# A change to a kernel

A Trainium2 kernel in Tile for eight cores. Each change is traced through the code before it is run; then its result is given, and at the end why.

## The inputs

From the reference program:

~~~python
kernel_name = 'mk_macaron_d1_jaxref_r8_68ff08'
_drawn_inputs = setup_float32
def setup_float32(seed: int=0):
    np.random.seed(seed)
    _w = jnp.asarray
    def _L0_attn_setup():
        import jax, jax.numpy as jnp
        import numpy as np
        D_MODEL = 128
        N_HEADS = 16
        D_K = D_MODEL // N_HEADS
        THETA = 10000.0
        def _rope(x, pos):
            half = D_K // 2
            inv_freq = THETA ** (-jnp.arange(0, half, dtype=jnp.float32) * 2.0 / D_K)
            ang = pos[:, None].astype(jnp.float32) * inv_freq[None, :]
            cos, sin = (jnp.cos(ang), jnp.sin(ang))
            x1, x2 = (x[..., 0::2], x[..., 1::2])
            r1 = x1 * cos - x2 * sin
            r2 = x1 * sin + x2 * cos
            out = jnp.stack([r1, r2], axis=-1).reshape(x.shape)
            return out
        key = jax.random.key(0)
        ks = jax.random.split(key, 5)
        b, s = (4, 256)
        sc = 1.0 / np.sqrt(D_MODEL)
        return {'x': jax.random.normal(ks[0], (b, s, D_MODEL), dtype=jnp.float32), 'Wq': jax.random.normal(ks[1], (D_MODEL, D_MODEL), dtype=jnp.float32) * sc, 'Wk': jax.random.normal(ks[2], (D_MODEL, D_MODEL), dtype=jnp.float32) * sc, 'Wv': jax.random.normal(ks[3], (D_MODEL, D_MODEL), dtype=jnp.float32) * sc, 'Wo': jax.random.normal(ks[4], (D_MODEL, D_MODEL), dtype=jnp.float32) * sc}
    _L0_attn_in = _L0_attn_setup()
    def _L0_ffn_setup():
        import jax, jax.numpy as jnp
        import numpy as np
        B, S, D, F, E = (4, 256, 128, 512, 8)
        LN_EPS = 1e-05
        key = jax.random.key(0)
        ks = jax.random.split(key, 6)
        sc = 0.02
        return {'x': jax.random.normal(ks[0], (B, S, D), dtype=jnp.float32), 'Wr': jax.random.normal(ks[1], (D, E), dtype=jnp.float32) * sc, 'br': jnp.zeros((E,), jnp.float32), 'ln_g': jnp.ones((D,), jnp.float32), 'ln_b': jnp.zeros((D,), jnp.float32), 'W1': jax.random.normal(ks[2], (E, D, F), dtype=jnp.float32) * sc, 'b1': jnp.zeros((E, F), jnp.float32), 'W2': jax.random.normal(ks[3], (E, F, D), dtype=jnp.float32) * sc, 'b2': jnp.zeros((E, D), jnp.float32)}
    _L0_ffn_in = _L0_ffn_setup()
    _d = {'L0_attn_x': _L0_attn_in['x'], 'L0_attn_Wq': _L0_attn_in['Wq'], 'L0_attn_Wk': _L0_attn_in['Wk'], 'L0_attn_Wv': _L0_attn_in['Wv'], 'L0_attn_Wo': _L0_attn_in['Wo'], 'L0_ffn_Wr': _L0_ffn_in['Wr'], 'L0_ffn_br': _L0_ffn_in['br'], 'L0_ffn_ln_g': _L0_ffn_in['ln_g'], 'L0_ffn_ln_b': _L0_ffn_in['ln_b'], 'L0_ffn_W1': _L0_ffn_in['W1'], 'L0_ffn_b1': _L0_ffn_in['b1'], 'L0_ffn_W2': _L0_ffn_in['W2'], 'L0_ffn_b2': _L0_ffn_in['b2']}
    _x0 = _d['L0_attn_x']
    _d['L0_attn_x'] = jax.random.normal(jax.random.fold_in(jax.random.key(0), 1), (4, 1024, 128), dtype=_x0.dtype)
    del _x0
    return _d
def setup_float32(seed=0):
    import zlib
    import numpy as np
    out = dict(_drawn_inputs(seed))
    spreads = {'L0_ffn_br': (0.0, 0.381),
     'L0_ffn_ln_g': (1.0, 0.6),
     'L0_ffn_ln_b': (0.0, 0.8),
     'L0_ffn_b1': (0.0, 0.8),
     'L0_ffn_b2': (0.0, 0.452)}
    factors = {'L0_ffn_Wr': 2.753, 'L0_ffn_W1': 4.869, 'L0_ffn_W2': 3.81}
    for name, (base, spread) in spreads.items():
        noise = np.random.default_rng([zlib.crc32(name.encode()), seed]).standard_normal(out[name].shape)
        drawn = base * np.exp(spread * noise) if base else spread * noise
        out[name] = jnp.asarray(drawn.astype(out[name].dtype))
    for name, factor in factors.items():
        out[name] = (out[name] * factor).astype(out[name].dtype)
    return out
def setup_inputs():
    return {k: jnp.asarray(v).astype(jnp.bfloat16) for k, v in setup_float32(0).items()}
~~~

## The kernel

This version passes the check below. Parts that the changes do not touch are left out, as marked.

~~~python
import numpy as np
import ml_dtypes
import concourse.bass as bass
import concourse.tile as tile
from concourse import mybir
from concourse.replica_groups import get_cc_xor_peer_info
BF = mybir.dt.bfloat16
F32 = mybir.dt.float32
I32 = mybir.dt.int32
A = mybir.AluOpType
F = mybir.ActivationFunctionType
X = mybir.AxisListType.X
# ... lines 13 to 17 left out
SCALE = 1.0 / float(np.sqrt(8.0))
SAFE = 75.0
def input_shard_spec():
    return {"L0_attn_x": (("core_a", "core_b"), None, None)}
def _tables():
# ... lines 23 to 26 left out
    cf = np.concatenate([ident, ident - 1.0 / 128.0, desc, hblk], axis=1)
    m16 = np.repeat(hblk[:, :, None], 64, axis=2).reshape(128, 1024)
    cb = np.concatenate([ident, m16, hblk @ hblk.T], axis=1).astype(ml_dtypes.bfloat16)
# ... lines 30 to 44 left out
    return cf, cb, sel, core.astype(ml_dtypes.bfloat16)
# ... lines 46 to 52 left out
    live = []
# ... lines 54 to 86 left out
def kernel(tc, ins, outs):
    nc = tc.nc
    out = outs[0]
    x_in = ins["L0_attn_x"]
# ... lines 91 to 95 left out
    PS = bass.MemoryType.PSUM
    with (
        tc.tile_pool(name="const", bufs=1) as cp,
        tc.tile_pool(name="work", bufs=2) as wp,
        tc.tile_pool(name="pp", bufs=12) as ppool,
        tc.tile_pool(name="psS", bufs=2, space=PS) as psS,
        tc.tile_pool(name="psO", bufs=1, space=PS) as psO,
        tc.tile_pool(name="psM", bufs=3, space=PS) as psM,
    ):
# ... lines 105 to 114 left out
        nc.scalar.dma_start(out=wr_b[:], in_=ins["L0_ffn_Wr"][:, :])
        cf = cp.tile([128, 280], F32, name="cf")
        nc.scalar.dma_start(out=cf[:], in_=cf_d[:, :])
        warm2 = cp.tile([128, 1], F32, name="warm2")
        nc.scalar.activation(warm2[:], warm[:], F.Exp)
# ... lines 120 to 122 left out
        nc.gpsimd.dma_start(out=gb_b[:, 0:1], in_=ins["L0_ffn_ln_g"][:].rearrange("(p o) -> p o", o=1))
        nc.gpsimd.dma_start(out=gb_b[:, 1:2], in_=ins["L0_ffn_ln_b"][:].rearrange("(p o) -> p o", o=1))
        br_b = cp.tile([128, 8], BF, name="br_b")
        nc.gpsimd.dma_start(out=br_b[:], in_=ins["L0_ffn_br"][:].partition_broadcast(128))
        nc.gpsimd.dma_start(out=sel[0:8, :], in_=sel_d[:, :])
        b1r = cp.tile([128, 512], BF, name="b1r")
        nc.gpsimd.memset(b1r[:], 0.0)
        b2r = cp.tile([8, 128], BF, name="b2r")
        dum = cp.tile([128, 512], BF, name="dum")
# ... lines 132 to 146 stand in the diff
            )
        ct = cp.tile([128, 1088], BF, name="ct")
        nc.sync.dma_start(out=ct[:], in_=core_d[bass.ds(cpar, 1), :, :].rearrange("o p f -> (o p) f"))
        nc.sync.dma_start(out=cb[:, 128:1280], in_=cb_d[:, 128:1280])
        identf = cf[:, 0:128]
        cmat = cf[:, 128:256]
        desc8 = cf[:, 256:264]
        hblk = cf[:, 264:280]
        identb = cb[:, 0:128]
# ... lines 156 to 162 left out
        one4 = cp.tile([128, 1], F32, name="one4")
        nc.vector.memset(one4[:], 1.0)
        powd = cp.tile([128, 1], F32, name="powd")
        nc.gpsimd.tensor_tensor(out=powd[:], in0=one4[:], in1=nhalf[:, 0:1], op=A.pow)
        ln2 = cp.tile([128, 1], F32, name="ln2")
        nc.vector.memset(ln2[:], float(np.log(2.0)))
        QK = [cp.tile([128, 2, 3, 64], BF, name=f"QK{t}") for t in range(4)]
        V = [cp.tile([128, 2, 16, 9], BF, name=f"V{t}") for t in range(4)]
        G = [cp.tile([128, 8, 128], BF, name=f"G{t}") for t in range(4)]
        x1 = [cp.tile([128, 128], F32, name=f"x1_{t}") for t in range(4)]
# ... lines 173 to 177 left out
        nc.scalar.copy(wr[:], wr_b[:])
        gb = cp.tile([128, 2], F32, name="gb")
        nc.scalar.copy(gb[:], gb_b[:])
        br = cp.tile([128, 8], F32, name="br")
        nc.scalar.copy(br[:], br_b[:])
        def dummy(n):
            dp = psO.tile([128, 512], F32, name="dp", tag="o")
            for _ in range(n):
                nc.tensor.matmul(dp[:], lhsT=dum[:, 0:128], rhs=dum[:], start=True, stop=True)
            return 512 * n
        def bankM():
            return psM.tile([128, 512], F32, name="bm", tag="m")
        def router(lps, sc, nt):
            small = lambda nm: wp.tile([128, nt, 8], F32, name=nm, tag=f"{nm}{nt}")
            bc = lambda ap: ap.unsqueeze(2).to_broadcast([128, nt, 8])
# ... lines 193 to 202 left out
            ohg = small("ohg")
            if nt == 1:
                nc.vector.scalar_tensor_tensor(out=L2[:, 0, :], in0=lps[:, 0, :], scalar=sc, in1=br[:], op0=A.mult, op1=A.add)
                nc.vector.reduce_max(out=mx[:], in_=L2[:], axis=X)
                nc.vector.scalar_tensor_tensor(out=val[:, 0, :], in0=L2[:, 0, :], scalar=mx[:], in1=desc8, op0=A.is_equal, op1=A.mult)
                nc.vector.reduce_max(out=m2[:], in_=val[:], axis=X)
                nc.vector.tensor_scalar(out=oh[:, 0, :], in0=val[:, 0, :], scalar1=m2[:], scalar2=None, op0=A.is_equal)
            else:
                L = small("L")
                nc.vector.tensor_tensor(out=L[:], in0=lps, in1=bc(sc), op=A.mult)
                nc.vector.tensor_tensor(out=L2[:], in0=L[:], in1=br[:].unsqueeze(1).to_broadcast([128, nt, 8]), op=A.add)
                nc.vector.reduce_max(out=mx[:], in_=L2[:], axis=X)
                eq = small("eq")
                nc.vector.tensor_tensor(out=eq[:], in0=L2[:], in1=bc(mx[:]), op=A.is_equal)
                nc.vector.tensor_tensor(out=val[:], in0=eq[:], in1=desc8.unsqueeze(1).to_broadcast([128, nt, 8]), op=A.mult)
                nc.vector.reduce_max(out=m2[:], in_=val[:], axis=X)
                nc.vector.tensor_tensor(out=oh[:], in0=val[:], in1=bc(m2[:]), op=A.is_equal)
            def gate():
                nc.gpsimd.tensor_tensor(out=ex[:], in0=L2[:], in1=bc(mx[:]), op=A.subtract)
                nc.scalar.activation(ex2[:], ex[:], F.Exp, bias=ln2[:])
                nc.vector.reduce_sum(out=ssum[:], in_=ex2[:], axis=X)
                nc.vector.reciprocal(out=rs[:], in_=ssum[:])
                nc.vector.tensor_tensor(out=ohg[:], in0=oh[:], in1=bc(rs[:]), op=A.mult)
                nc.gpsimd.tensor_tensor(out=ghb[:], in0=oh[:], in1=bc(rs[:]), op=A.mult)
                return ohg
            def gate_t(gT):
                gp = psM.tile([8, 512], BF, name="gtp", tag="m")
                for i in range(nt):
                    nc.tensor.transpose(gp[:, i * 128 : i * 128 + 128], ghb[:, i, :], identb)
                nc.vector.tensor_copy(out=gT, in_=gp[:, 0 : nt * 128])
# ... lines 233 to 241 stand in the diff
                hb = psS.tile([128, 4, N], F32, name="hps", tag="S")
                hv = [hb[:, c, :] for c in range(4)]
            else:
                bks = [bankM() for _ in range(4 // per)]
                hv = [bks[c // per][:, (c % per) * N : (c % per) * N + N] for c in range(4)]
            u = N * 0.0005
            yield (0.0, 4 * u)
            for c in range(4):
                nc.tensor.matmul(hv[c], lhsT=b1r[:, c::4], rhs=ohT, start=(c % per == 0), stop=False, skip_group_check=True)
            for e in range(8):
                if pre is not None:
                    yield from pre(e)
                if e == 6 and gate_t is not None:
                    yield (0.0, 0.1 * nt)
                    gate_t()
                t = yield (0.0, 4 * u)
                for c in range(4):
                    nc.tensor.matmul(hv[c], lhsT=w1[e // 2][:, e % 2, c::4], rhs=xm_of(e), start=False, stop=(e == 7), skip_group_check=True)
            hs = wp.tile([128, 4, N], BF, name="hs", tag=f"hs{nt}")
            for k in range(4 // per):
                src = hv[k * per].rearrange("p n -> p n") if per == 1 else None
                if hpool is psS:
# ... lines 264 to 266 left out
                if act and k % 2 == 0:
                    nc.scalar.activation(hs[:, k * per : k * per + per, :], src, F.Relu)
                else:
                    nc.vector.tensor_scalar(out=hs[:, k * per : k * per + per, :], in0=src, scalar1=0.0, scalar2=None, op0=A.max)
            rdy = t + 4 * u + (1.0 if act or nt == 1 else 1.6)
            for i in range(nt):
                sl = slice(i * 128, i * 128 + 128)
                ysel = wp.tile([128, 8, 128], BF, name="ysel")
                for hf in range(2):
# ... lines 276 to 288 stand in the diff
            yb = bankM()[:, 0:128]
            nc.tensor.matmul(yb, lhsT=gTi, rhs=b2r[:], start=True, stop=False)
            for e in range(8):
# ... lines 292 to 297 stand in the diff
        nc.gpsimd.memset(ohT2[:], 0.0)
        gT1 = cp.tile([8, 512], BF, name="gT1")
        def front():
            dummy(9)
            wps = bankM()
            nc.tensor.matmul(wps[:, 0:8], lhsT=cmat, rhs=wr[:], start=True, stop=True)
            wrc = cp.tile([128, 2, 8], BF, name="wrc")
            nc.scalar.copy(wrc[:, 0, :], wps[:, 0:8])
            xtp = psS.tile([128, 4, 128], BF, name="xtp", tag="S")
            for i in range(4):
                nc.tensor.transpose(xtp[:, i, :], xall[:, i, :], identb)
            xT = cp.tile([128, 512], BF, name="xT")
            nc.scalar.copy(xT[:], xtp[:].rearrange("p a b -> p (a b)"))
            mv = wp.tile([128, 4, 2], F32, name="mv4")
            ab = wp.tile([128, 2, 4], F32, name="ab4")
            rr = wp.tile([128, 2, 4], F32, name="rr4")
            sts = wp.tile([128, 4, 6], F32, name="st4")
            for i in range(4):
                nc.vector.bn_stats(out=sts[:, i, :], in_=xall[:, i, :])
            for i in range(4):
                nc.vector.bn_aggr(out=mv[:, i, :], in_=sts[:, i, :])
            nc.vector.tensor_scalar(out=ab[:, 0, :], in0=mv[:, :, 1], scalar1=EPS, scalar2=None, op0=A.add)
            nc.gpsimd.tensor_tensor(out=rr[:, 0, :], in0=ab[:, 0, :], in1=nhalf[:, 0:4], op=A.pow)
# ... lines 321 to 327 stand in the diff
                    nc.tensor.matmul(lps[:, i, :], lhsT=xT[:, i * 128 : i * 128 + 128], rhs=wrc[:, k, :], start=(k == 0), stop=(k == 1))
            dummy(10)
            oh, gate, gate_t = router(lps, rr[:, 0, :], 4)
            nb = wp.tile([128, 4], F32, name="nb4")
            nc.gpsimd.tensor_tensor(out=nb[:], in0=mv[:, :, 0], in1=rr[:, 1, :], op=A.mult)
            nbn = wp.tile([128, 4], F32, name="nbn4")
            nc.gpsimd.tensor_scalar(out=nbn[:], in0=nb[:], scalar1=-1.0, scalar2=None, op0=A.mult)
            zc = cp.tile([128, 4, 128], BF, name="zc")
            for i in range(2):
                nc.scalar.activation(zc[:, i, :], xall[:, i, :], F.Identity, bias=nbn[:, i : i + 1], scale=rr[:, 1, i : i + 1])
            for i in range(2, 4):
# ... lines 339 to 344 stand in the diff
            nc.vector.tensor_copy(out=ohT1[0:8, :], in_=otp[:].rearrange("p a b -> p (a b)"))
            xnT = cp.tile([128, 512], BF, name="xnT4")
            ztp = psS.tile([128, 4, 128], BF, name="ztp", tag="S")
            for i in range(4):
                nc.tensor.transpose(ztp[:, i, :], zc[:, i, :], identb)
            for i in range(2):
                nc.scalar.activation(xnT[:, 256 * i : 256 * i + 256], ztp[:, 2 * i : 2 * i + 2, :].rearrange("p a b -> p (a b)"), F.Identity, bias=gb[:, 1:2], scale=gb[:, 0:1])
            dummy(6)
            mk = cp.tile([128, 4, 512], BF, name="mk4")
            def masks(e):
                if e == 0:
                    for k in range(3):
                        yield from mask1(k)
                elif e + 2 < 8:
                    yield from mask1(e + 2)
            def mask1(e):
                yield (0.0, 0.3)
                mp = bankM()
                nc.tensor.matmul(mp[:], lhsT=sel[:, e * 128 : e * 128 + 128], rhs=ohT1[:], start=True, stop=True)
                if e % 2 == 0:
                    nc.vector.tensor_tensor(out=xm1[:, e, :], in0=mp[:], in1=xnT[:], op=A.mult)
                else:
# ... lines 367 to 400 stand in the diff
            nc.vector.bn_aggr(out=mv[:], in_=st[:])
            ab = wp.tile([128, 1], F32, name="ab2")
            nc.vector.tensor_scalar(out=ab[:], in0=mv[:, 1:2], scalar1=EPS, scalar2=None, op0=A.add)
            rr = wp.tile([128, 1], F32, name="rr2")
            nc.gpsimd.tensor_tensor(out=rr[:], in0=ab[:], in1=nhalf[:, 0:1], op=A.pow)
            xa = wp.tile([128, 128], BF, name="xa")
            nc.vector.tensor_scalar(out=xa[:], in0=x1[t][:], scalar1=mv[:, 0:1], scalar2=rr[:, 0:1], op0=A.subtract, op1=A.mult)
            now = yield (now + 2.0, 0.1)
            xps = psM.tile([128, 128], BF, name="xps", tag="m")
            nc.tensor.transpose(xps[:], xa[:], identb)
            xaT = wp.tile([128, 128], BF, name="xaT")
            nc.scalar.copy(xaT[:], xps[:])
            now = yield (now + 0.6, 0.45)
            qk = psM.tile([128, 4, 128], F32, name="qk", tag="m")
            for i in range(4):
                nc.tensor.matmul(qk[:, i, :], lhsT=wT[:, i, :], rhs=xaT[:], start=True, stop=True)
            vp = psM.tile([64, 2, 128], F32, name="vp", tag="m")
            for hb in range(2):
                nc.tensor.matmul(vp[:, hb, :], lhsT=xaT[:, 64 * hb : 64 * hb + 64], rhs=wT[:, 4, :], start=True, stop=True)
            sq = wp.tile([128, 128], BF, name="sq")
            nc.scalar.activation(sq[:], qk[:, 0, :], F.Square)
            sqs[t] = sq
            ev["sq", t] = now + 0.45 + 0.5
            t1 = wp.tile([128, 2, 128], F32, name="t1")
            t2 = wp.tile([128, 2, 128], F32, name="t2")
            cos = ct[:, t * 128 : t * 128 + 128].unsqueeze(1).to_broadcast([128, 2, 128])
            sin = ct[:, 512 + t * 128 : 640 + t * 128].unsqueeze(1).to_broadcast([128, 2, 128])
            nc.vector.tensor_tensor(out=t1[:], in0=qk[:, 0:2, :], in1=cos, op=A.mult)
            nc.vector.tensor_tensor(out=t2[:], in0=qk[:, 2:4, :], in1=sin, op=A.mult)
            nc.vector.tensor_tensor(out=QK[t][:, :, 0:2, :].rearrange("p h a j -> p a h j"), in0=t1[:].rearrange("p a (h j) -> p a h j", h=2),
                in1=t2[:].rearrange("p a (h j) -> p a h j", h=2), op=A.add)
            nc.scalar.copy(V[t][0:64, :, :, 0:8], vp[:].rearrange("p s (h d) -> p s h d", d=8))
            for arm in tc.SwitchCoreId([POOL], n=128):
                pi = _peer(arm, (arm.logical % 8) ^ 1)
                kw = dict(remote_sem=cc.sems[t], pid=pi.peer_pid, routing_id=pi.peer_routing_id, dma_engine_mask=pi.peer_dma_mask)
                for hb in range(2):
                    cc.remote_dma(QK[t][:, hb, 2, :], QK[t][:, hb, 1, :], **kw)
                cc.remote_dma(V[t][64:128], V[t][0:64], **kw)
            ev["own", t] = now + 0.45 + 1.0
            ev["kv", t] = now + 0.45 + 1.2 + 2.5
        hblkb = cp.tile([128, 16], BF, name="hblkb")
# ... lines 442 to 448 stand in the diff
            nc.vector.tensor_scalar(out=gc[:], in0=gp, scalar1=1.0e3, scalar2=-1.0e3, op0=A.min, op1=A.max)
            gs = cp.tile([128, 128], BF, name="gs")
            nc.gpsimd.tensor_tensor(out=gs[:], in0=gc[:], in1=bmask, op=A.mult)
            now = yield (now + 1.2, 0.1)
            g2 = bankM()[:, 0:128]
            nc.tensor.matmul(g2, lhsT=gs[:], rhs=gs[:], start=True, stop=True)
            g2s = cp.tile([128, 128], BF, name="g2s")
            nc.vector.tensor_copy(out=g2s[:], in_=g2)
            now = yield (now + 0.8, 0.1)
            g4 = bankM()[:, 0:128]
# ... lines 459 to 462 left out
            nc.gpsimd.tensor_tensor(out=g8[:], in0=g4s[:], in1=g4s[:], op=A.mult)
            rsum = cp.tile([128, 1], F32, name="rsum")
            nc.vector.reduce_sum(out=rsum[:], in_=g8[:], axis=X)
            now = yield (now + 2.5, 0.1)
            hp = bankM()
            nc.tensor.matmul(hp[0:16, 0:1], lhsT=hblk, rhs=rsum[:], start=True, stop=True)
            tr8 = cp.tile([16, 1], F32, name="tr8")
            nc.vector.tensor_copy(out=tr8[:], in_=hp[0:16, 0:1])
            root = cp.tile([16, 1], F32, name="root")
# ... lines 472 to 478 stand in the diff
        mxs = cp.tile([16, 4], F32, name="mxs")
        def guard(half):
            for t in (2 * half, 2 * half + 1):
                now = yield (at_ev(("sq", t)), 0.07)
                nps = bankM()[0:16, 0:128]
                nc.tensor.matmul(nps, lhsT=hblkb[:], rhs=sqs[t][:], start=True, stop=True)
                nc.vector.reduce_max(out=mxs[:, t : t + 1], in_=nps, axis=X)
# ... lines 486 to 505 stand in the diff
        def build_bq(s, eng):
            t, hb = s // 2, s % 2
            bq = bqh[s // 4][:, s % 4]
            eng.tensor_tensor(
                out=bq, in0=QK[t][:, hb, 0, :].unsqueeze(1).to_broadcast([128, 16, 64]), in1=m16, op=A.mult
            )
            return bq
        def op_view(ob, hb):
            return ob[:, 144 * hb : 144 * hb + 144].rearrange("p (j v) -> p j v", v=18)
        def normalise(ob, sfx=""):
            at = wp.tile([128, 2, 8, 8], BF, name="at", tag="at" + sfx)
            rz = wp.tile([128, 2, 8], F32, name="rz", tag="rz" + sfx)
            ov = ob[:, 0:288].rearrange("p (s j v) -> p s j v", s=2, v=18)
            for par in range(2):
                ps_ = slice(64 * par, 64 * par + 64)
                nc.vector.reciprocal(out=rz[ps_, :, :], in_=ov[ps_, :, :, 9 * par + 8])
                nc.vector.tensor_tensor(
                    out=at[ps_, :, :, :], in0=ov[ps_, :, :, 9 * par : 9 * par + 8], in1=rz[ps_, :, :].unsqueeze(3).to_broadcast([64, 2, 8, 8]), op=A.mult
                )
            return at
        def proj_t(ob, at, sfx=""):
            aps = ob[0:64, 288:416].bitcast(BF).rearrange("p (s q) -> p s q", s=2)
            for hb in range(2):
                nc.tensor.transpose(aps[:, hb, :], at[:, hb].rearrange("p j d -> p (j d)"), identb)
# ... lines 530 to 532 left out
        def proj_o(ob, aT, w):
            wps = ob[:, 0:128]
            for hb in range(2):
                hs_ = slice(64 * hb, 64 * hb + 64)
                for par in range(2):
                    nc.tensor.matmul(wps[hs_, :], lhsT=aT[:, hb, 64 * par : 64 * par + 64], rhs=w[:, par, :], start=(par == 0), stop=(par == 1), skip_group_check=True)
            return wps
        def true_max(half):
            n = 4 * half + 4
            mb = cp.tile([128, n + 3, 2, 64], BF, name=f"mb{half}")
            nc.vector.memset(mb[:, 0 : n - 1], 0.0)
            nc.vector.memset(mb[:, n : n + 3], NEG)
            nc.vector.tensor_copy(out=mb[:, n - 1], in_=cmask.unsqueeze(1).to_broadcast([128, 2, 64]))
# ... lines 546 to 551 stand in the diff
                mo = i // 8 * 128
                sp = psS.tile([128, 1024], F32, name="slp", tag="S")
                for kt in range(n):
                    blk = sp[:, kt * 128 : kt * 128 + 128]
                    nc.tensor.matmul(blk, lhsT=mbf[:, bass.ds((kt + 3) * 128 - mo, 128)], rhs=identb, start=True, stop=False, skip_group_check=True)
                    nc.tensor.matmul(
                        blk, lhsT=bqf[:, bass.ds(i * 128, 128)], rhs=QK[kt // 2][:, kt % 2, 1:3, :],
                        start=False, stop=True, skip_group_check=True,
                    )
                mx = wp.tile([128, 1], F32, name="smx")
                nc.vector.reduce_max(out=mx[:], in_=sp[:, 0 : n * 128], axis=X)
                nm = wp.tile([128, 1], F32, name="snm")
                nc.vector.tensor_scalar(out=nm[:], in0=mx[:], scalar1=-SCALE, scalar2=None, op0=A.mult)
                pe = wp.tile([128, 1024], BF, name="spe", bufs=1)
                nc.scalar.activation(pe[:, 0 : n * 128], sp[:, 0 : n * 128], F.Exp, scale=SCALE, bias=nm[:])
                acc = sp[:, 512:530]
                for kt in range(n):
                    tp = sp[:, 64 * kt : 64 * kt + 64].bitcast(BF)
                    nc.tensor.transpose(tp, pe[:, kt * 128 : kt * 128 + 128], identb)
                    pT = wp.tile([128, 128], BF, name="spT")
                    nc.vector.tensor_copy(out=pT[:], in_=tp)
                    nc.tensor.matmul(
                        acc, lhsT=pT[:], rhs=V[kt // 2][:, kt % 2, bass.ds(j2, 2), :], start=(kt == 0), stop=(kt == n - 1), skip_group_check=True,
                    )
                nc.vector.tensor_copy(out=osf[:, bass.ds(i * 18, 18)], in_=acc)
            for i, t in enumerate((2 * half, 2 * half + 1)):
                ob = psS.tile([128, 512], F32, name="obt", tag="S")
                at = normalise(osb[:, 2 * i : 2 * i + 2].rearrange("p s j v -> p (s j v)"), "s")
# ... lines 580 to 585 stand in the diff
            units = [(s, kt) for s in range(4 * half, 4 * half + 4) for kt in range(s + 1)]
            pts = {}
            eend = {}
# ... lines 589 to 595 stand in the diff
                    return INF
                r = bqt[units[ns][0]]
                return max(r, eend[ns - 2] + 0.05) if ns >= 2 else r
            def rp():
                if npv >= ns:
                    return INF
                s, kt = units[npv]
                r = eend[npv] + 0.1
                if kt == 0 and s % 2 == 0 and s > 0:
                    r = max(r, ev.get(("ob", s // 2 - 1), INF))
                return r
            while npv < n:
                nxt_s = rs() <= rp()
                dg = ns < n and units[ns][0] == units[ns][1]
                now = yield ((lambda: min(rs(), rp())), (0.95 if dg else 0.47) if nxt_s else 0.24, (2048 if dg else 1024) if nxt_s else 144)
                if rs() <= now:
                    s, kt = units[ns]
                    tk, hk = kt // 2, kt % 2
                    sp = psS.tile([128, 2, 512], F32, name="sp", tag="S")
                    for g in range(2):
                        if kt == s:
                            nc.tensor.matmul(
                                sp[:, g, :], lhsT=identb, rhs=cmask.unsqueeze(1).to_broadcast([128, 8, 64]), start=True, stop=False, skip_group_check=True
                            )
                    for g in range(2):
                        nc.tensor.matmul(
                            sp[:, g, :], lhsT=QK[tk][:, hk, 1:3, :].rearrange("p a j -> p (a j)"), rhs=bqs[s][:, 8 * g : 8 * g + 8, :],
# ... lines 623 to 625 left out
                    nc.scalar.activation(pt[:], sp[:].rearrange("p g f -> p (g f)"), F.Exp, scale=SCALE)
                    pts[ns] = pt
                    act = max(act, now + 0.3 + 0.25) + 1.06
                    eend[ns] = act
                    ns += 1
                else:
# ... lines 632 to 643 left out
                    if s % 2 == 1 and kt == s:
                        ev["pv", t] = now + 0.4
        def fin_att(t):
            now = yield (at_ev(("pv", t)), 0.0)
            ob = ob_of[t]
            at = normalise(ob)
            now = yield (now + 1.0, 0.15)
            aT = proj_t(ob, at)
            now = yield (now + 0.55, 0.2)
            wps = proj_o(ob, aT, woT[t // 2])
            nc.vector.tensor_tensor(out=x2[t][:], in0=wps, in1=x1[t][:], op=A.add)
            ev["ob", t] = now + 0.6
            ev["x2", t] = now + 0.6
        def moe2(tiles):
            nt = len(tiles)
            N = 128 * nt
            last = 3 in tiles
            now = yield (at_ev(*[("x2", t) for t in tiles]), 0.0)
            mv = wp.tile([128, nt, 2], F32, name="mv", tag=f"mv{nt}")
            for i, tt in enumerate(tiles):
# ... lines 664 to 667 left out
            nc.vector.tensor_scalar(out=ab[:, 0, :], in0=mv[:, :, 1], scalar1=1.0 + EPS, scalar2=EPS * EPS, op0=A.mult, op1=A.add)
            nc.vector.tensor_scalar(out=ab[:, 1, :], in0=mv[:, :, 1], scalar1=EPS, scalar2=None, op0=A.add)
            rr = wp.tile([128, 2, nt], F32, name="rr", tag=f"rr{nt}")
            nc.gpsimd.tensor_tensor(out=rr[:], in0=ab[:], in1=nhalf[:, 0 : 2 * nt].rearrange("p (a b) -> p a b", a=2), op=A.pow)
            z = wp.tile([128, nt, 128], F32, name="z", tag=f"z{nt}")
            for i, tt in enumerate(tiles):
                nc.vector.tensor_scalar(
                    out=z[:, i, :], in0=x2[tt][:], scalar1=mv[:, i, 0:1], scalar2=rr[:, 0, i : i + 1], op0=A.subtract, op1=A.mult
                )
            sA = wp.tile([128, nt], F32, name="sA", tag=f"sA{nt}")
# ... lines 678 to 684 stand in the diff
            zT = wp.tile([128, N], F32, name="zT", tag=f"zT{nt}")
# ... lines 686 to 701 stand in the diff
            xm = wp.tile([128, 8, N], BF, name="xm", tag=f"xm{nt}", bufs=1 if nt > 1 else 2)
            ne = 512 // N
            rdy = [now + 0.7]
            xmr = {}
            def masks(e):
                if e % ne == 0:
                    n0 = e if e == 0 else e + ne
                    for e0 in ([0, ne] if e == 0 else [e + ne]):
                        if e0 >= 8:
                            continue
                        t = yield (rdy[0], 0.3)
# ... lines 713 to 718 stand in the diff
                        xmr[e0] = t + 1.2
                    yield (xmr[e], 0.0)
            def finish(i, yb, te):
# ... lines 722 to 728 stand in the diff
                if me == 0:
                    tot = 0
                    for r in range(1, 8):
                        a = get_cc_xor_peer_info(arm.logical + r, r, node_id_4=arm.node_id_4)
                        tot += bin(a.peer_dma_mask).count("1")
                    cc.wait_inc(cc.sems[4 + t], tot, acquire=[G[t][:, 1:8, :]])
                else:
                    pi = _peer(arm, 0)
# ... lines 737 to 742 left out
        shared = [QK[t][:, hb, 2, :] for t in range(4) for hb in range(2)] + [V[t][64:128] for t in range(4)] + [G[t][:, 1:8, :] for t in range(4)]
        with tc.collective(replica_groups=[list(range(8))], shared_outs=shared, sems=8) as cc:
            def fin1(half):
                def f(i, yb, te):
                    t = 2 * half + i
                    nc.vector.tensor_tensor(out=x1[t][:], in0=yb, in1=xall[:, t, :], op=A.add)
                    ev["x1", t] = te + 0.4
                return f
            with tc.manual_schedule(engines={ET.PE, ET.DVE, ET.Activation}):
                gate1, masks1, gt1 = front()
            with tc.manual_schedule(engines={ET.PE, ET.Activation}):
                ohg1 = gate1()
                A_, B_ = slice(0, 256), slice(256, 512)
                def m1b():
                    yield (0.0, 0.0)
                    yield from layers(2, ohT1[:, B_], gT1[:, B_], lambda e: xm1[:, e, B_], lambda i: ohg1[:, 2 + i, :], fin1(1), psS, True)
                def guards():
                    yield from guard(0)
# ... lines 761 to 769 stand in the diff
                    if not ob_of or ("x2", 3) in ev:
                        n = min(int(gap * 0.6 / 0.26), -(-int(short) // 512))
                        return dummy(n) if n > 0 else 0
                    if ("x2", max(ob_of)) in ev:
                        return 0
                    ob = ob_of[max(ob_of)]
                    n = min(int(gap * 0.6 / 0.05), -(-int(short) // 96))
                    for _ in range(n):
# ... lines 778 to 786 stand in the diff
~~~

## The check

Each version is built for the chip and then run in the instruction-level simulator with its race detector on. The run must end, and the outputs must be finite and agree with the reference within bounds. A version can fail by a data race, a semaphore race, a deadlock, NaN or inf, wrong values, a read of memory that it has not written, or a refusal by the build. The simulator fills memory that was never written with NaN and refuses most reads of bytes that still belong to an earlier tile. Tile gives a tile its slot at its first write; tiles of one tag take their slots in the order in which the code first writes them, while other ready work may be reordered; a deadlock over slots is found when the kernel is built.

## Change 1, to the kernel above

~~~diff
--- before.py
+++ after.py
@@ -132,15 +132,15 @@
         nc.vector.memset(dum[:], 0.0)
         nc.gpsimd.dma_start(out=b1r[0:8, :], in_=ins["L0_ffn_b1"][:, :])
         nc.gpsimd.dma_start(out=b2r[:], in_=ins["L0_ffn_b2"][:, :])
+        wqkvo = cp.tile([128, 4, 128], BF, name="wqkvo")
+        for i, nm in enumerate(("Wq", "Wk", "Wv", "Wo")):
+            nc.sync.dma_start(out=wqkvo[:, i, :], in_=ins["L0_attn_" + nm][:, :])
         w1 = []
         for q in range(4):
             a = cp.tile([128, 2, 512], BF, name=f"w1_{q}")
             nc.sync.dma_start(out=a[:], in_=ins["L0_ffn_W1"][2 * q : 2 * q + 2, :, :].rearrange("e d f -> d e f"))
             w1.append(a)
         w2t = [cp.tile([128, 4, 4, 128], BF, name=f"w2_{q}") for q in range(2)]
-        wqkvo = cp.tile([128, 4, 128], BF, name="wqkvo")
-        for i, nm in enumerate(("Wq", "Wk", "Wv", "Wo")):
-            nc.sync.dma_start(out=wqkvo[:, i, :], in_=ins["L0_attn_" + nm][:, :])
         for q in range(2):
             nc.sync.dma_start(
                 out=w2t[q][:], in_=ins["L0_ffn_W2"][4 * q : 4 * q + 4, :, :].rearrange("e (p c) d -> p e c d", c=4)
@@ -233,9 +233,11 @@
             return oh, gate, gate_t
         ev = {}
         spawned = []
+        def tail():
+            return ("pv", 3) in ev
         def at_ev(*names):
             return lambda: max(ev.get(n, INF) for n in names)
-        def layers(nt, ohT, gT, xm_of, ohg_of, finish, hpool, act, pre=None, gate_t=None):
+        def layers(nt, ohT, gT, xm_of, ohg_of, finish, hpool, act, pre=None, gate_t=None, wide_ok=False):
             N = nt * 128
             per = 512 // N
             if hpool is psS:
@@ -276,13 +278,19 @@
                     yp = None
                     for c in range(4):
                         t = yield (rdy, 0.26)
+                        if c == 0 and hf == 0:
+                            wide = psS.tile([128, 2, 512], F32, name="yps", tag="S") if wide_ok or tail() else None
                         if c == 0:
-                            yp = bankM()
-                        nc.tensor.matmul(yp[:], lhsT=hs[:, c, sl], rhs=w2t[hf][:, :, c, :], start=(c == 0), stop=(c == 3))
-                    nc.vector.tensor_tensor(
-                        out=ysel[:, 4 * hf : 4 * hf + 4, :], in0=yp[:].rearrange("p (e d) -> p e d", e=4),
-                        in1=ohg_of(i)[:, 4 * hf : 4 * hf + 4].unsqueeze(2).to_broadcast([128, 4, 128]), op=A.mult,
-                    )
+                            yp = bankM()[:] if wide is None else wide[:, hf, :]
+                        nc.tensor.matmul(yp, lhsT=hs[:, c, sl], rhs=w2t[hf][:, :, c, :], start=(c == 0), stop=(c == 3))
+                    if hf == 1 and tail():
+                        for e in range(4, 8):
+                            nc.scalar.activation(ysel[:, e, :], yp[:, (e - 4) * 128 : (e - 3) * 128], F.Copy, scale=ohg_of(i)[:, e : e + 1])
+                    else:
+                        nc.vector.tensor_tensor(
+                            out=ysel[:, 4 * hf : 4 * hf + 4, :], in0=yp.rearrange("p (e d) -> p e d", e=4),
+                            in1=ohg_of(i)[:, 4 * hf : 4 * hf + 4].unsqueeze(2).to_broadcast([128, 4, 128]), op=A.mult,
+                        )
                 spawned.append(combine(i, ysel, gT[:, sl], finish, t + 1.25))
         def combine(i, ysel, gTi, finish, rdy):
             t = yield (rdy, 0.6)
@@ -292,6 +300,29 @@
                 nc.tensor.matmul(yb, lhsT=identb, rhs=ysel[:, e, :], start=False, stop=(e == 7))
             finish(i, yb, t + 0.6)
         xm1 = cp.tile([128, 8, 512], BF, name="xm1")
+        wT = cp.tile([128, 5, 128], BF, name="wT")
+        woT = [cp.tile([64, 2, 128], BF, name=f"woT{h}") for h in range(2)]
+        wop = cp.tile([128, 2, 64], BF, name="wop")
+        def prep_w():
+            pw = psS.tile([128, 4, 128], BF, name="pw", tag="S")
+            for i in range(3):
+                nc.tensor.transpose(pw[:, i, :], wqkvo[:, i, :], identb)
+            for i, dst in ((0, 0), (1, 1), (2, 4)):
+                nc.scalar.copy(wT[:, dst, :], pw[:, i, :])
+            for i in range(2):
+                sv = pw[:, i, :].rearrange("p (i two) -> p i two", two=2)
+                dv = wT[:, 2 + i, :].rearrange("p (i two) -> p i two", two=2)
+                nc.scalar.mul(dv[:, :, 0], sv[:, :, 1], -1.0)
+                nc.scalar.copy(dv[:, :, 1], sv[:, :, 0])
+            wov = wqkvo[:, 3, :].rearrange("p (j two d) -> p two j d", two=2, d=8)
+            for par in range(2):
+                nc.gpsimd.tensor_copy(out=wop[:, par, :].rearrange("p (j d) -> p j d", d=8), in_=wov[:, par])
+        def prep_wo():
+            pw2 = psM.tile([64, 2, 128], BF, name="pw2", tag="m")
+            for par in range(2):
+                nc.tensor.transpose(pw2[:, par, :], wop[:, par, :], identb)
+            nc.scalar.copy(woT[0][:], pw2[:])
+            nc.scalar.copy(woT[1][:], pw2[:])
         ohT1 = cp.tile([128, 512], BF, name="ohT1")
         nc.vector.memset(ohT1[:], 0.0)
         ohT2 = cp.tile([128, 2, 256], BF, name="ohT2")
@@ -321,7 +352,7 @@
             nc.vector.tensor_scalar(out=ab[:, 1, :], in0=mv[:, :, 1], scalar1=1.0 + EPS, scalar2=EPS * EPS, op0=A.mult, op1=A.add)
             nc.gpsimd.tensor_tensor(out=rr[:, 1, :], in0=ab[:, 1, :], in1=nhalf[:, 0:4], op=A.pow)
             nc.vector.tensor_tensor(out=wrc[:, 1, :], in0=wps[:, 0:8], in1=wrc[:, 0, :], op=A.subtract)
-            dummy(3)
+            prep_w()
             lps = bankM()[:, 0:32].rearrange("p (i e) -> p i e", e=8)
             for i in range(4):
                 for k in range(2):
@@ -339,6 +370,7 @@
                 nc.vector.tensor_scalar(
                     out=zc[:, i, :], in0=xall[:, i, :], scalar1=mv[:, i, 0:1], scalar2=rr[:, 1, i : i + 1], op0=A.subtract, op1=A.mult
                 )
+            prep_wo()
             otp = psM.tile([8, 4, 128], BF, name="otp", tag="m")
             for i in range(4):
                 nc.tensor.transpose(otp[:, i, :], oh[:, i, :], identb)
@@ -367,34 +399,9 @@
                     nc.scalar.copy(mk[:, e // 2, :], mp[:])
                     nc.vector.tensor_tensor(out=xm1[:, e, :], in0=mk[:, e // 2, :], in1=xnT[:], op=A.mult)
             return gate, masks, lambda: gate_t(gT1[:])
-        wT = cp.tile([128, 5, 128], BF, name="wT")
-        woT = [cp.tile([64, 2, 128], BF, name=f"woT{h}") for h in range(2)]
-        def prep_w():
-            t = yield (1.0, 0.4)
-            pw = psM.tile([128, 4, 128], BF, name="pw", tag="m")
-            for i in range(3):
-                nc.tensor.transpose(pw[:, i, :], wqkvo[:, i, :], identb)
-            for i, dst in ((0, 0), (1, 1), (2, 4)):
-                nc.scalar.copy(wT[:, dst, :], pw[:, i, :])
-            for i in range(2):
-                sv = pw[:, i, :].rearrange("p (i two) -> p i two", two=2)
-                dv = wT[:, 2 + i, :].rearrange("p (i two) -> p i two", two=2)
-                nc.scalar.mul(dv[:, :, 0], sv[:, :, 1], -1.0)
-                nc.scalar.copy(dv[:, :, 1], sv[:, :, 0])
-            wop = cp.tile([128, 2, 64], BF, name="wop")
-            wov = wqkvo[:, 3, :].rearrange("p (j two d) -> p two j d", two=2, d=8)
-            for par in range(2):
-                nc.scalar.copy(wop[:, par, :].rearrange("p (j d) -> p j d", d=8), wov[:, par])
-            t = yield (t + 1.8, 0.2)
-            pw2 = psM.tile([64, 2, 128], BF, name="pw2", tag="m")
-            for par in range(2):
-                nc.tensor.transpose(pw2[:, par, :], wop[:, par, :], identb)
-            nc.scalar.copy(woT[0][:], pw2[:])
-            nc.scalar.copy(woT[1][:], pw2[:])
-            ev["w"] = t + 1.0
         sqs = {}
         def qkv(t):
-            now = yield (at_ev(("x1", t), "w"), 0.0)
+            now = yield (at_ev(("x1", t)), 0.0)
             st = wp.tile([128, 6], F32, name="st")
             nc.vector.bn_stats(out=st[:], in_=x1[t][:])
             mv = wp.tile([128, 2], F32, name="mvq")
@@ -442,7 +449,7 @@
         nc.scalar.copy(hblkb[:], hblk)
         kq = cp.tile([16, 1], F32, name="kq")
         def key_bound():
-            now = yield (at_ev("w"), 0.1)
+            now = yield (0.3, 0.1)
             gp = bankM()[:, 0:128]
             nc.tensor.matmul(gp, lhsT=wT[:, 1, :], rhs=wT[:, 1, :], start=True, stop=True)
             gc = cp.tile([128, 128], F32, name="gc")
@@ -472,7 +479,11 @@
             nc.gpsimd.tensor_tensor(out=root[:], in0=tr8[:], in1=eighth[0:16, :], op=A.pow)
             big = cp.tile([16, 1], F32, name="big")
             nc.gpsimd.tensor_scalar(out=big[:], in0=root[:], scalar1=500.0, scalar2=1.0e25, op0=A.is_ge, op1=A.mult)
-            nc.gpsimd.tensor_tensor(out=kq[:], in0=root[:], in1=big[:], op=A.add)
+            rb = cp.tile([16, 1], F32, name="rb")
+            nc.gpsimd.tensor_tensor(out=rb[:], in0=root[:], in1=big[:], op=A.add)
+            ri = cp.tile([16, 1], F32, name="ri")
+            nc.vector.reciprocal(out=ri[:], in_=rb[:])
+            nc.vector.tensor_scalar(out=kq[:], in0=ri[:], scalar1=(SAFE / SCALE) ** 2 / 128.0, scalar2=None, op0=A.mult)
             ev["kq"] = now + 1.5
         bqs = {}
         bqh = [cp.tile([128, 4, 16, 64], BF, name=f"bqh{h}") for h in range(2)]
@@ -486,20 +497,17 @@
             now = yield (at_ev("kq"), 0.0)
             pr = wp.tile([16, 1], F32, name="pr")
             nc.vector.scalar_tensor_tensor(
-                out=pr[:], in0=mxs[:, 2 * half + 1 : 2 * half + 2], scalar=mxs[:, 2 * half : 2 * half + 1], in1=kq[:], op0=A.max, op1=A.mult
+                out=pr[:], in0=mxs[:, 2 * half + 1 : 2 * half + 2], scalar=mxs[:, 2 * half : 2 * half + 1], in1=kq[:], op0=A.max, op1=A.is_gt
             )
             now = yield (now + 0.8, 0.05)
             bp = bankM()
-            nc.tensor.matmul(bp[0:1, 0:16], lhsT=pr[:], rhs=cf[0:16, 0:16], start=True, stop=True)
-            bm_ = wp.tile([1, 1], F32, name="bmx")
-            nc.vector.reduce_max(out=bm_[:], in_=bp[0:1, 0:16], axis=X)
+            nc.tensor.matmul(bp[0:1, 0:1], lhsT=pr[:], rhs=one4[0:16, :], start=True, stop=True)
             fl = wp.tile([1, 1], I32, name="fl")
-            nc.vector.tensor_scalar(out=fl[:], in0=bm_[:], scalar1=(SAFE / SCALE) ** 2 / 128.0, scalar2=None, op0=A.is_gt)
+            nc.vector.tensor_scalar(out=fl[:], in0=bp[0:1, 0:1], scalar1=1.0, scalar2=None, op0=A.min)
             for t in (2 * half, 2 * half + 1):
                 cc.wait_inc(cc.sems[t], 48, acquire=[QK[t][:, 0, 2, :], QK[t][:, 1, 2, :], V[t][64:128]])
             yield (max(now + 0.6, ev["kv", 2 * half + 1]), 0.8)
-            for k in range(4):
-                bqs[4 * half + k] = build_bq(4 * half + k, nc.vector)
+            bqs[4 * half] = build_bq(4 * half, nc.vector)
             v = nc.values_load(fl[0:1, 0:1], min_val=0, max_val=1)
             with tc.If(v > 0):
                 true_max(half)
@@ -546,6 +554,8 @@
             mbf = mb[:].rearrange("p n a q -> p (n a q)")
             osb = cp.tile([128, 4, 8, 18], F32, name=f"osb{half}")
             bqf = bqh[half][:].rearrange("p k h q -> p (k h q)")
+            for k in range(1, 4):
+                build_bq(4 * half + k, nc.vector)
             osf = osb[:].rearrange("p k j v -> p (k j v)")
             with tc.For_i(0, 32) as i:
                 j2 = (i % 8) * 2
@@ -580,6 +590,8 @@
                 wps = proj_o(ob, proj_t(ob, at, "s"), woT[half])
                 nc.vector.tensor_tensor(out=x1[t][:], in0=wps, in1=x1[t][:], op=A.add)
             nc.vector.memset(bqf, 0.0)
+            for t in (2 * half, 2 * half + 1):
+                nc.vector.memset(QK[t][:, :, 0, :], 0.0)
             nc.vector.memset(woT[half][:], 0.0)
         ob_of = {}
         def attention(half):
@@ -589,7 +601,9 @@
             ns = npv = 0
             act = 0.0
             now = yield (at_ev(("guard", half)), 0.0)
-            bqt = {s: now + 0.5 * (k > 0) + 1.2 * k for k, s in enumerate(range(4 * half, 4 * half + 4))}
+            for k in range(1, 4):
+                bqs[4 * half + k] = build_bq(4 * half + k, nc.vector if k == 1 else nc.gpsimd)
+            bqt = {4 * half + k: now + (0.0, 1.0, 2.6, 4.9)[k] for k in range(4)}
             n = len(units)
             def rs():
                 if ns >= n or ns >= npv + 10:
@@ -678,7 +692,7 @@
             nc.gpsimd.tensor_tensor(out=sA[:], in0=rr[:, 1, :], in1=ab[:, 0, :], op=A.mult)
             sB = wp.tile([128, nt], F32, name="sB", tag=f"sB{nt}")
             nc.gpsimd.tensor_tensor(out=sB[:], in0=sA[:], in1=rr[:, 0, :], op=A.mult)
-            now = yield (now + 1.0 + 0.9 * nt, 0.27 * nt)
+            now = yield (now + 2.2 + 0.6 * nt, 0.27 * nt)
             zps = bankM()
             for i in range(nt):
                 nc.tensor.transpose(zps[:, i * 128 : i * 128 + 128], z[:, i, :], identf)
@@ -686,16 +700,16 @@
             nc.vector.tensor_copy(out=zT[:], in_=zps[:, 0:N])
             xnT = wp.tile([128, N], BF, name="xnT", tag=f"xnT{nt}")
             nc.vector.tensor_scalar(out=xnT[:], in0=zps[:, 0:N], scalar1=gb[:, 0:1], scalar2=gb[:, 1:2], op0=A.mult, op1=A.add)
-            now = yield (now + 0.3 * nt + 0.7, 0.1 * nt)
+            now = yield (now + 0.4 * nt + 0.8, 0.1 * nt)
             lps = bankM()[:, 0 : 8 * nt].rearrange("p (i e) -> p i e", e=8)
             for i in range(nt):
                 nc.tensor.matmul(lps[:, i, :], lhsT=zT[:, i * 128 : i * 128 + 128], rhs=wr[:], start=True, stop=True)
             oh, gate, gate_t = router(lps, sB[:] if nt > 1 else sB[:, 0:1], nt)
-            now = yield (now + 1.5, 0.1 * nt)
+            now = yield (now + 1.5 + 0.5 * nt, 0.1 * nt)
             otp = psM.tile([8, 512], BF, name="otp", tag="m")
             for i in range(nt):
                 nc.tensor.transpose(otp[:, i * 128 : i * 128 + 128], oh[:, i, :], identb)
-            ohT = ohT2[:, tiles[0] // 2, 0:N]
+            ohT = ohT2[:, tiles[0] // 2, 128 * (tiles[0] % 2) : 128 * (tiles[0] % 2) + N]
             nc.vector.tensor_copy(out=ohT[0:8, :], in_=otp[:, 0:N])
             gT = wp.tile([8, N], BF, name="gT", tag=f"gT{nt}")
             ohg = gate()
@@ -713,6 +727,10 @@
                         mp = bankM()[:].rearrange("p (e n) -> p e n", e=ne)
                         for k in range(ne):
                             nc.tensor.matmul(mp[:, k, :], lhsT=sel[:, (e0 + k) * 128 : (e0 + k) * 128 + 128], rhs=ohT, start=True, stop=True)
+                        if tail() and e0 // ne % 2 == 1:
+                            mk = wp.tile([128, ne, N], BF, name="mkt")
+                            nc.scalar.copy(mk[:], mp)
+                            mp = mk[:]
                         nc.vector.tensor_tensor(
                             out=xm[:, e0 : e0 + ne, :], in0=mp, in1=xnT[:].unsqueeze(1).to_broadcast([128, ne, N]), op=A.mult
                         )
@@ -722,7 +740,7 @@
                 t = tiles[i]
                 nc.vector.tensor_tensor(out=G[t][:, 0, :], in0=yb, in1=x2[t][:], op=A.add)
                 gather(t)
-            yield from layers(nt, ohT, gT[:], lambda e: xm[:, e, :], lambda i: ohg[:, i, :], finish, psS if last else psM, last, masks, lambda: gate_t(gT[:]))
+            yield from layers(nt, ohT, gT[:], lambda e: xm[:, e, :], lambda i: ohg[:, i, :], finish, psM, last, masks, lambda: gate_t(gT[:]))
         def gather(t):
             for arm in tc.SwitchCoreId([POOL], n=128):
                 me = arm.logical % 8
@@ -761,9 +779,6 @@
                     ev["guard", 0] = 0.0
                     yield from guard(1)
                     ev["guard", 1] = 0.0
-                def moe2s():
-                    yield from moe2([0, 1])
-                    yield from moe2([2, 3])
                 def fill(gap, short):
                     if short <= 0:
                         return 0
@@ -778,9 +793,9 @@
                         nc.tensor.matmul(ob[:, 416:512], lhsT=dum[:, 0:128], rhs=dum[:, 0:96], start=False, stop=False, skip_group_check=True)
                     return 96 * n
                 _merge([
-                    attention(0), attention(1), fin_att(0), fin_att(1), fin_att(2), fin_att(3), guards(),
+                    moe2([3]), attention(0), attention(1), fin_att(0), fin_att(1), fin_att(2), fin_att(3), guards(),
                     qkv(0), qkv(1), qkv(2), qkv(3),
                     key_bound(),
-                    layers(2, ohT1[:, A_], gT1[:, A_], lambda e: xm1[:, e, A_], lambda i: ohg1[:, i, :], fin1(0), psS, True, masks1, gt1),
-                    prep_w(), m1b(), moe2s(),
+                    layers(2, ohT1[:, A_], gT1[:, A_], lambda e: xm1[:, e, A_], lambda i: ohg1[:, i, :], fin1(0), psS, True, masks1, gt1, True),
+                    m1b(), moe2([0, 1]), moe2([2]),
                 ], fill, spawned)
~~~

### Trace

1. Hunks, in order:
   - The `wqkvo` loads move ahead of the `w1` loads.
   - `tail()` and a `wide_ok` argument are added.
   - The second FFN matmul may use `wide`, a [128, 2, 512] F32 tile of tag "S". In the tail, half 1 is scaled on ScalarE.
   - `wT`, `woT`, `wop`, `prep_w`, `prep_wo` move up and run inside `front()`. `pw` takes tag "S", and the `wop` copies go to GpSimd.
   - `ev["w"]` disappears.
   - `kq` becomes a threshold and the flag is a count.
   - `build_bq` for k = 1..3 moves into `attention` and `true_max`, and `true_max` also zeroes the queries.
   - `moe2` gets new delays, a new `ohT` slice and a tail mask copy `mkt`, and always uses psM.
   - `moe2s` becomes three generators: [0, 1], [2], [3].

2. PSUM total. Tag "S" is 4 KiB = 2 banks, times 2 slots = 4 banks; psO has 1 and psM 3. That makes 8. `wide` is 4096 bytes and `pw` 1024 bytes, so neither enlarges "S".

3. Does anything read the moved weights too early? `wqkvo` is allocated and loaded before `front()` is called. `prep_w` writes `wT[:, 0]`, `[:, 1]`, `[:, 4]`, `[:, 2]`, `[:, 3]`, all five rows. GpSimd writes both `wop[:, par, :]`, SBUF to SBUF, before `prep_wo` transposes them. `woT[0]` and `woT[1]` are filled from `pw2` [64, 2, 128]. `key_bound` (start 0.3) and `qkv` run in `_merge`, after `front()`. The printed users of "w" are both rewritten.

4. Slots in `front()`. Order of "S": `xtp`, `pw`, `ztp`. `ztp` needs one freed; `xtp` ends with the ScalarE copy to `xT`, earlier in code. Order of "m": `wps`, `lps`, `pw2`, `otp`. `otp` needs `wps`, whose last reader is the `wrc[:, 1, :]` subtraction before `prep_w()`. No cycle arises.

5. `wide` in layers A: `psS.tile` comes after the yield of c = 0, hf = 0, and the first matmul follows in the same step. hf 0 fills bank 0 and hf 1 bank 1, each with its own start flag at c = 0, so each zero region stays in its own bank. The DVE read of half 0 is in another bank than the matmuls of half 1. For `m1b`, `wide_ok` is False and `tail()` is False, so `yp` is a psM bank. If `tail()` flips between halves, `wide` is still None and half 1 takes `bankM()`.

6. Could the two "S" slots run out with `m1b`'s `hb` open? `hb` of A is freed by its relu, before `wide` of i = 0. Then `hb` of B and `wide` 0 hold both. `wide` 1 needs `wide` 0 freed; its readers are the two ysel multiplies, already in the code. Slots come from a free pool, so `hb` of B need not be the one returned. Attention's `sp` waits for `("guard", 0)`, which needs `x1[1]`, which needs both `wide` tiles of A consumed. At most two are live there.

7. Later `wide` tiles need `("pv", 3)`, set after the last PV unit, so no `sp` follows. Tiles [2] and [3] have nt = 1, one `wide` each, hence two slots. This suffices.

8. The tail ScalarE multiply: `yp[:, (e-4)*128 : (e-3)*128]` is [128, 128], `ysel[:, e, :]` is [128, 128], and the scale is a [128, 1] fp32 operand. The Trainium skill's ScalarE page gives scale as an immediate or a [128, 1] pointer, and ScalarE may read PSUM. bf16 goes to SBUF, so the PSUM write-width rule does not apply.

9. The guard arithmetic. Before: max × (root + big) > 45000/128 = 351.6. Now max > 351.6/(root + big), the same test for positive values. With big = 1e25, `kq` is about 3.5e-23, a normal fp32. `pr` is 0 or 1 on 16 rows; the matmul with `one4[0:16, :]` counts them into [1, 1]; min with 1.0 yields the int32 flag. `values_load` has range 0 to 1. It holds.

10. Are the bq blocks present on both paths? Without the If, `attention` writes k = 1..3 before any unit; k = 0 was written in the guard. With the If, `true_max` builds 1..3 before the `For_i` reads `bqf`, then zeroes `bqf` and `QK[t][:, :, 0, :]`, so rebuilt blocks are zero, and `woT[half]` is zero too. GpSimd's operands are all SBUF.

11. nt = 1, newly exercised. In the router, `sc` = `sB[:, 0:1]` and the nt == 1 branch writes `L2`, `mx`, `val`, `m2`, `oh` with matching shapes. In `layers`, N = 128 and per = 4, so one bank holds four 128-column groups. `start=(c % per == 0)` clears only at c = 0, and the other groups find clear bits and overwrite. The slice of `ohT2` is row 1, 0:128 for [2] and 128:256 for [3]; its rows 8 and up are zeroed by the memset. `xm` has bufs 2 for two users. In `masks`, ne = 4: e = 0 emits 0 and 4; e = 4 finds 8 and skips. `mkt` is [128, 4, 128], filled by ScalarE, then read.

12. The psM slots under three generators. [0, 1] keeps two banks from its bias matmuls to its relu; [2] keeps one. Could both be held together, leaving none for `mp` or `gate_t`? PE order is fixed by the manual schedule, so such an overlap would block PE on a bank whose release is behind it: a deadlock at build. Before, `moe2s` ran one after the other.

13. Estimate. x2[2] follows x2[1] by about 11 attention units × 1.06 = 11.7. From x2, [0, 1] needs about 3.4 + 1.6 + 2.5 + 0.7 = 8 before its banks are taken; [2] needs about 7, so it takes its bank near 19. The layer of [0, 1] has about 6 of PE work; attention takes 0.47 + 0.24 of every 1.06, so it could stretch past 20. Overlap is therefore conceivable. Against it, [0, 1] stands before [2] in the list given to `_merge`. `_merge` itself is left out, so the choice is not decided by printed lines.

14. [2] and [3] together hold two banks with one left for single-step users, and in the tail their `yp` goes to psS. That pair is safe.

15. Weighing: values, shapes and initialisation close. The riskiest new access is `wide` in tag "S", closed by the `("pv", 3)` condition and by A's consumption before attention. The remaining doubt is psM exhaustion between [0, 1] and [2], which depends on the unprinted merge. The forecast is a pass, with deadlock as the main alternative.

Verdict before the run: it passes the check (chance of passing: 66 in 100).

### Result

The version passed the check.

## Why change 1 passed

A near version deadlocked:

~~~text
concourse.bass_interp.DeadlockException: Deadlock detected!
Tile slp_1463 (needed by I-1442, BassTileConditionalBlock from kernel.py::512) is waiting for a slot of tag 'S' of pool 'psS' (bufs=2); only 1 of that tag's slots is held (by yps_1410), but this control-flow block can't start until as many are free as its body uses.
If the tiles on a line above must be live at the same time, raise bufs= for their tag or give some of them another tag.
Core 0, ins I-1531, InstTensorTensor from kernel.py::517 deadlocked waiting for instruction I-1527, InstMemset from kernel.py::592 to complete in instruction I-1531
[cut]
~~~

From that version to this one:

~~~diff
--- before.py
+++ after.py
@@ -238,5 +238,5 @@
         def at_ev(*names):
             return lambda: max(ev.get(n, INF) for n in names)
-        def layers(nt, ohT, gT, xm_of, ohg_of, finish, hpool, act, pre=None, gate_t=None):
+        def layers(nt, ohT, gT, xm_of, ohg_of, finish, hpool, act, pre=None, gate_t=None, wide_ok=False):
             N = nt * 128
             per = 512 // N
@@ -280,5 +280,5 @@
                         t = yield (rdy, 0.26)
                         if c == 0 and hf == 0:
-                            wide = psS.tile([128, 2, 512], F32, name="yps", tag="S") if hpool is psS or ("pv", 3) in ev else None
+                            wide = psS.tile([128, 2, 512], F32, name="yps", tag="S") if wide_ok or tail() else None
                         if c == 0:
                             yp = bankM()[:] if wide is None else wide[:, hf, :]
@@ -797,5 +797,5 @@
                     qkv(0), qkv(1), qkv(2), qkv(3),
                     key_bound(),
-                    layers(2, ohT1[:, A_], gT1[:, A_], lambda e: xm1[:, e, A_], lambda i: ohg1[:, i, :], fin1(0), psS, True, masks1, gt1),
+                    layers(2, ohT1[:, A_], gT1[:, A_], lambda e: xm1[:, e, A_], lambda i: ohg1[:, i, :], fin1(0), psS, True, masks1, gt1, True),
                     m1b(), moe2([0, 1]), moe2([2]),
                 ], fill, spawned)
~~~

The near version broke at the two-slot tag "S" around the conditional `with tc.If(v > 0): true_max(half)`. Its body first writes `slp` and `obt` in tag "S", and the message states the rule: the block cannot start until as many slots are free as its body uses. A `wide` tile still held at that point, whose readers come after the block, closes a cycle.

The near version chose `wide` with `hpool is psS or ("pv", 3) in ev`. Both first-MoE layer calls pass psS, so `m1b` took `yps` tiles too. Tiles 2 and 3 of `m1b` can be in flight when `guard(0)` emits its block. The message shows `slp_1463` waiting, one "S" slot held by `yps_1410`, and the `InstTensorTensor` of line 517, the multiply in `build_bq`, waiting for the `InstMemset` of line 592, which by the hunk numbers is `nc.vector.memset(bqf, 0.0)` at the end of `true_max`.

The passing version asks `wide_ok or tail()`. Only the A_ layer passes True. Its `wide` tiles are read by the `ysel` multiplies, which lead through `combine` and `fin1(0)` to `ev["x1", 0]` and `ev["x1", 1]`, then `qkv`, `ev["sq", t]`, and only then the block of `guard(0)`. For `yp`, `m1b` falls back to `bankM()`. `tail()` needs `("pv", 3)`, which comes after `guard(1)`.

On a chip. No chip run of this version is shown, and a pass in the simulator leaves that open.

The trace in hindsight. The forecast was right. Steps 5 to 7 decided it: the `yp` of `m1b` stays on psM, and A's `wide` tiles are consumed before attention. They tested `sp`, however, and missed the conditional block, whose whole-body slot demand is what the near version's run shows failing; the same chain through `x1[1]` covers A's `wide` tiles there. The `hb` of `m1b` is also of tag "S", and no printed line of the kernel puts its relu before the block of `guard(0)`; the near version's message does: `yps_1410` is a tile of `m1b`, taken after that relu, and the two versions have the same yields.

Step 2's bank sum recounts to 4 + 1 + 3 = 8. Step 9's 45000/128 = 351.6 and about 3.5e-23 recount too.

Step 13's timings were estimates, and `_merge` is left out. Its 0.7 should not count toward taking the banks: `rdy = [now + 0.7]` gates only the masks, while the bias matmuls wait on `yield (0.0, 4 * u)`. The pass settles the doubt of steps 12 and 13 for this build: no psM deadlock between `moe2([0, 1])` and `moe2([2])`.

To carry over. When a tile of a shared PSUM tag gets a new user, check every conditional block whose body uses that tag: enough slots for the body must be free, or be freed by work that neither the manual schedule nor a dependency holds behind the block.
